# A change to a kernel

A Trainium2 kernel in raw Bass. Each change is traced through the code before it is run; then its result is given, and at the end why.

## The inputs

From the reference program:

~~~python
kernel_name = 'mk_gps_d2_gnn_r32_6c3144'
~~~

The reference program's inputs, by name, type and shape:

~~~text
x: float32 [3125, 256]
src: int32 [50000]
dst: int32 [50000]
edge_weight: float32 [50000]
L0_gnn_Ws: float32 [4, 256, 64]
L0_gnn_bs: float32 [4, 64]
L0_gnn_aw: float32 [4, 129]
L0_gnn_ab: float32 [4]
L0_mix_W_qkv: float32 [256, 768]
L0_mix_b_qkv: float32 [768]
L0_mix_W_out: float32 [256, 256]
L0_mix_b_out: float32 [256]
L0_ffn_gate_w: float32 [256, 16]
L0_ffn_gate_b: float32 [16]
L0_ffn_w1: float32 [16, 256, 512]
L0_ffn_b1: float32 [16, 512]
L0_ffn_w2: float32 [16, 512, 256]
L0_ffn_b2: float32 [16, 256]
L0_ffn_gamma: float32 [256]
L0_ffn_beta: float32 [256]
L1_gnn_W: float32 [256, 256]
L1_gnn_att_src: float32 [4, 64]
L1_gnn_att_dst: float32 [4, 64]
L1_gnn_bias: float32 [256]
L1_mix_w_norm1: float32 [256]
L1_mix_w_qkv: float32 [256, 768]
L1_mix_w_out: float32 [256, 256]
L1_mix_b_out: float32 [256]
L1_mix_w_norm2: float32 [256]
L1_ffn_Wr: float32 [256, 8]
L1_ffn_br: float32 [8]
L1_ffn_W1: float32 [8, 256, 512]
L1_ffn_b1: float32 [8, 512]
L1_ffn_W2: float32 [8, 512, 256]
L1_ffn_b2: float32 [8, 256]
L1_ffn_gamma: float32 [256]
L1_ffn_beta: float32 [256]
~~~

## The kernel

This version passes the check below. Parts that the changes do not touch are left out, as marked.

~~~python
from contextlib import ExitStack
import concourse.bass as bass
from concourse import mybir
F32 = mybir.dt.float32
I32 = mybir.dt.int32
U32 = mybir.dt.uint32
BF16 = mybir.dt.bfloat16
ALU = mybir.AluOpType
ACT = mybir.ActivationFunctionType
AX = mybir.AxisListType.X
P = 128
NN = 3125
# ... lines 13 to 18 left out
NE = 50000
# ... lines 20 to 24 left out
ROW = D + H
G0_SIZE = 2 * P
G0_BINS = TN
G0_N = (NE + G0_BINS * (G0_SIZE - 1)) // G0_SIZE
G0_TILES = 2 * G0_N
# ... lines 30 to 62 left out
    def done(self, ins):
        ins.then_inc(self.sem, 1)
        self.n += 1
        return ins
# ... lines 67 to 77 left out
def wait_alone(eng, sem, value):
    eng.wait_ge(sem, value)
    eng.nop(nofuse=True)
# ... lines 81 to 210 left out
        bank = self.ctx.enter_context(self.nc.psum_tensor(f"{self.stage}_{name}", [P, 512], dt))
# ... lines 212 to 221 left out
def stage_project0(nc, a, k):
    with ExitStack() as ctx:
# ... lines 224 to 462 left out
        def _(dve):
# ... lines 464 to 508 left out
            def slots_of_all_bins(g):
# ... lines 510 to 521 left out
                o.done(nc.vector.tensor_reduce(slot[:, g], wide[:].rearrange("p b c -> p c b"), AX, ALU.add))
# ... lines 523 to 533 left out
            group_bins(o, k["bin0"][:], column, reached, ps_vf, ps_qk, iota_g, G0_BINS, G0_N + 8, s_col, s_row, 0)
# ... lines 535 to 549 left out
            for c in range(DC):
                for j in range(2):
# ... lines 552 to 556 left out
                    o.done(nc.vector.tensor_reduce(wa[:, c, j, :], wprod[:].rearrange("p (h o) -> p h o", h=H),
                                                   AX, ALU.add))
            for j in range(2):
# ... lines 560 to 564 left out
                o.done(nc.vector.tensor_reduce(biasa[:, j, :], wprod[0:NP].rearrange("p (h o) -> p h o", h=H),
                                               AX, ALU.add))
# ... lines 567 to 572 left out
            def step(t, norm_ahead):
                o.enter(t, 3 + R1) if not isinstance(t, int) else None
# ... lines 575 to 594 left out
                o.leave(TN - 2) if not isinstance(t, int) else None
# ... lines 596 to 649 left out
        def _(pe):
# ... lines 651 to 655 left out
            turn_starts(nc, pe, start, ps_vf, ps_qk, reached, k["ident"], k["one"], G0_BINS, G0_N + 8, s_col, s_row, 0)
# ... lines 657 to 665 left out
            def project(t):
                wait_alone(pe, s_xTs, t + 1)
                if not (isinstance(t, int) and t == 0):
# ... lines 669 to 709 left out
                    last = mm(ps_mix[:, c, :], kvT[:, b, c * P:(c + 1) * P], wout[:, b, :], start=b == 0, stop=b == DC - 1)
            last.then_inc(s_kw, 1)
            pe.wait_ge(s_kws, 1)
            pe.sem_inc(s_mix, 1)
            with pe.Fori(0, TN) as t:
                wait_alone(pe, s_qv, t + 1)
                for j in range(2):
                    for c in range(DC):
                        last = nc.tensor.transpose(ps_T[:, j * DC + c, 0:NP], qv[:, j, c * P:(c + 1) * P], k["ident"][0:NP, 0:NP])
                last.then_inc(s_qvT, 1)
                wait_alone(pe, s_qvTs, t + 1)
                wait_alone(pe, s_mixd, t + 1)
                for j in range(2):
                    for c in range(DC):
                        last = mm(ps_mix[0:NP, j, :], qvT[:, j * DC + c, :], (kw if j == 0 else wout)[:, c, :], start=c == 0,
                                  stop=c == DC - 1)
                last.then_inc(s_mix, 1)
def stage_edges0(nc, a, k):
    with ExitStack() as ctx:
        m = Memory(nc, ctx, "e0")
        RING = 8
        PARTS = 3
        AHEAD = 3
        rec = m.sb("rec", [P, G0_TILES + 2 * AHEAD, 4])
        awb = m.sb("awb", [P, H, 2 * HD + 1])
        abb = m.sb("abb", [P, H])
        const = m.sb("const", [P, G0_TILES, H])
        index = rec[:, 0:G0_TILES, 0].bitcast(I32)
        rows = m.sb("rows", [P, 2 * RING, ROW])
        hot = m.sb("hot", [P, 2 * RING, NP])
        hotT = m.sb("hotT", [NP, 2, 2, P], BF16)
        score = m.sb("score", [P, 2, 2, H])
        state = m.sb("state", [NP, RING, ROW])
        acc = k["acc0"]
        GROUPS = G0_N + 8
        bins = m.sb("bins", [1, GROUPS])
        same = m.sb("same", [NP, GROUPS])
        pick = m.sb("pick", [G0_BINS, GROUPS])
        turned = m.sb("turned", [G0_BINS, H, NP])
        source = m.sb("source", [NP, GROUPS, H])
        source3 = m.sb("source3", [NP, GROUPS, PARTS, H], BF16)
        identb = m.sb("identb", [P, P], BF16)
        ps_T = [ctx.enter_context(nc.psum_tensor(f"e0_ps_T{i}", [P, 2, 512], BF16)) for i in range(2)]
        ps_A = m.banks("ps_A", 4)
        ps_E = [ps_A[:, n, ROW:ROW + 2 * PARTS * H].rearrange("p (a x) -> p a x", a=2) for n in range(4)]
        WIDE = G1_N + 1
        digits = m.sb("digits", [P, 7, PLANE_EDGES])
        lane, edge, high, low, key, slot, tile = [digits[:, n, :] for n in range(7)]
        tiles = m.sb("tiles", [P, WIDE])
        steps = m.sb("steps", [P, 2, WIDE + 1], BF16)
        marks = m.sb("marks", [P, 2, 2, P], BF16)
        s_in = m.sem("in")
        s_w1 = m.sem("expert_weights")
        s_const = m.sem("const_ready")
        s_bin = m.sem("blocks_spread")
        s_turn = m.sem("source_scores_turned")
        s_turnk = m.sem("source_scores_turned_kept")
        s_pick = m.sem("picks_ready")
        s_src = m.sem("source_scores_picked")
        s_srck = m.sem("source_parts_ready")
        s_keep = m.sem("sums_kept")
        s_a = m.sem("scalar_steps")
        s_idx = m.sem("index_staged")
        s_rows = [m.sem(f"rows{i}") for i in range(RING)]
        s_hot = m.sem("one_hot")
        s_T = m.sem("one_hot_T")
        s_Tk = m.sem("one_hot_T_kept")
        s_E = m.sem("source_scores")
        s_sc = m.sem("scores")
        s_w = m.sem("weights")
        s_wm = m.sem("weighted_rows")
        s_agg = m.sem("added_up")
        s_acc = m.sem("accumulated")
        s_v = m.sem("vector_steps")
        s_place = m.sem("place_steps")
        s_blank = m.sem("blank_operands")
        s_digits = m.sem("digits_ready")
        s_mark = m.sem("lane_marks")
        s_step = m.sem("tile_steps")
        s_col = m.sem("column_room")
        block = ctx.enter_context(nc.Block(no_gpsimd_drain=True))
        def column(i, q):
            return i * (RING // 2) + (q // 2 - RING // 2)
        def placing(i, q, odd):
            return i is not None and not isinstance(i, int) and q % 2 == odd
        @block.sync
        def _(sp):
            sp.dma_start(rec[:, 0:G0_TILES, :].rearrange("p t f -> p (t f)"),
                         k["sorted0"][0:P * G0_TILES, :].rearrange("(p t) f -> p (t f)", p=P)).then_inc(s_in, 16)
            sp.dma_start(awb[:].rearrange("p h o -> p (h o)"),
                         a["L0_gnn_aw"].rearrange("h o -> (h o)").partition_broadcast(P)).then_inc(s_in, 16)
            sp.dma_start(abb[:], a["L0_gnn_ab"].partition_broadcast(P)).then_inc(s_in, 16)
            for e in range(E0):
                load_weight(sp, k["w1"][:, e], a["L0_ffn_w1"][e], s_w1)
            sp.wait_ge(s_w1, 16 * E0)
        @block.gpsimd
        def _(pool):
            pool.wait_ge(s_idx, 1)
            for s in range(G0_N):
                if s >= RING:
                    wait_alone(pool, s_agg, s - RING + 1)
                for j in range(2):
                    pool.indirect_dma_start(
                        out=rows[:, s % RING * 2 + j, :], out_offset=None, in_=k["table"],
                        in_offset=bass.IndirectOffsetOnAxis(ap=rec[:, s * 2 + j, 0:1].bitcast(U32), axis=0)
                    ).then_inc(s_rows[s % RING], 16)
        def turns(eng, step, tail=()):
            for q in range(RING):
                step(q, q, 0)
            with eng.Fori(1, G0_N // RING) as i:
                for q in range(RING):
                    step(i * RING + q, q, i)
            for s in range(G0_N // RING * RING, G0_N):
                step(s, s % RING, s // RING)
            for s in tail:
                step(G0_N + s, (G0_N + s) % RING, None)
        @block.vector
        def _(dve):
            o = Order(dve, s_v)
            def one_hot(s, q):
                for j in range(2):
                    last = nc.vector.tensor_scalar(hot[:, q * 2 + j, :], k["iota"][:, 0:NP],
                                                   rec[:, bass.ds(s * 2 + j, 1), 1:2].rearrange("p a b -> p (a b)"), None, ALU.is_equal)
                last.then_inc(s_hot, 1)
# ... lines 834 to 842 stand in the diff
                o.settle()
                nc.vector.tensor_tensor(sc, sc, rows[:, q * 2:q * 2 + 2, D:], ALU.add).then_inc(s_sc, 1)
            def weigh(s, q):
                r = rows[:, q * 2:q * 2 + 2, 0:D].rearrange("p a (h c) -> p a h c", h=H)
                w = rows[:, q * 2:q * 2 + 2, D:].unsqueeze(3)
                dve.wait_ge(s_w, s + 1)
                nc.vector.tensor_tensor(r, r, spread(w, P, 2, H, HD), ALU.mult).then_inc(s_wm, 1)
            def accumulate(s, q):
                before = state[:, (q - 1) % RING, :]
                if not (isinstance(s, int) and s == 0):
                    dve.wait_ge(s_acc, s)
                wait_alone(dve, s_keep, s + 1)
                dve.wait_ge(s_agg, s + 1)
                nc.vector.scalar_tensor_tensor(state[:, q, :], before, same[:, bass.ds(s, 1)], ps_A[0:NP, q % 4, 0:ROW],
                                               ALU.mult, ALU.add).then_inc(s_acc, 1)
            def mark(c, q):
                wait_alone(dve, s_col, c + 1)
                at = bass.ds(c, 1)
                for n, digit in enumerate((high, low)):
                    last = v.tensor_scalar(marks[:, q // 2 % 2, n, :], k["iota"][:], lane[:, at], digit[:, at], ALU.is_equal, ALU.mult)
                last.then_inc(s_mark, 1)
            v = nc.vector
            v.memset(marks[:], 0.0).then_inc(s_blank, 1)
            v.memset(steps[:], 0.0).then_inc(s_blank, 1)
            dve.wait_ge(s_in, 48)
            v.tensor_copy(index, rec[:, 0:G0_TILES, 0]).then_inc(s_idx, 1)
            o.done(v.memset(state[:, RING - 1, :], 0.0))
            o.done(v.memset(same[:, 0:1], 0.0))
            v.tensor_copy(identb[:], k["ident"][:]).then_inc(s_pick, 1)
            v.tensor_copy(bins[:], k["bin0"][:]).then_inc(s_pick, 1)
            nc.vector.memset(k["all_sums"], 0.0).then_inc(s_const, 1)
            nc.vector.memset(rec[:, G0_TILES:, :], -1.0).then_inc(s_const, 1)
            for h in range(H):
                nc.vector.tensor_scalar(const[:, :, h], rec[:, 0:G0_TILES, 2], awb[:, h, 2 * HD:], abb[:, h:h + 1],
                                        ALU.mult, ALU.add).then_inc(s_const, 1)
            dve.wait_ge(s_const, 2 + H)
            for s in range(AHEAD):
                one_hot(s, s)
            dve.wait_ge(s_bin, 1)
            spread_bins = ps_A[:, 0, 0:GROUPS]
            v.tensor_scalar(pick[:], spread_bins[0:G0_BINS], k["number"][0:G0_BINS, :], None, ALU.is_equal).then_inc(s_pick, 1)
            o.done(v.tensor_copy(source[:, :, 0], spread_bins[0:NP]))
            o.settle()
            o.done(v.tensor_tensor(same[:, 1:], source[:, 1:, 0], source[:, 0:GROUPS - 1, 0], ALU.is_equal))
            o.settle()
            dve.wait_ge(s_src, 1)
            for h in range(H):
                o.done(v.tensor_copy(source[:, :, h], ps_A[0:NP, 2 + h // 2, h % 2 * GROUPS:(h % 2 + 1) * GROUPS]))
            o.settle()
            for n in range(PARTS):
                o.done(v.tensor_copy(source3[:, :, n, :], source[:]))
                o.settle()
                if n + 1 < PARTS:
                    o.done(v.tensor_tensor(source[:], source[:], source3[:, :, n, :], ALU.subtract))
                    o.settle()
            dve.sem_inc(s_srck, 1)
            peeled = o.n
            def step(s, q, i):
                first, over = i is not None and isinstance(i, int), i is None
                if first:
                    o.n = peeled + 2 * s
                elif not over and q == 0:
                    o.enter(i - 1, 2 * RING)
                if not (first and s < 1 or over and s > G0_N):
                    weigh(s - 1, (q - 1) % RING)
                if not over:
                    scores(s, q, i)
                    one_hot(s + AHEAD, (q + AHEAD) % RING)
                    if first and s == AHEAD:
                        places = Order(dve, s_place)
                        mine = slice(SCATTERS, SCATTERS + PLANE_EDGES)
                        number_tiles(places, tiles, k["iota"])
                        place_digits(places, k["row1"][:, mine], k["record1"][:, mine, :], lane, edge, high, low, key, slot, tile)
                        dve.sem_inc(s_digits, 1)
                    if placing(i, q, 0):
                        mark(column(i, q), q)
                if not (first and s < 3):
                    accumulate(s - 3, (q - 3) % RING)
                if not first and not over and q == RING - 1:
                    o.leave(G0_N // RING - 1)
            turns(dve, step, range(3))
        @block.scalar
        def _(act):
            def evacuate(s, q):
                act.wait_ge(s_T, s + 1)
                nc.scalar.activation(hotT[:, q % 2], ps_T[q % 2][0:NP, :, 0:P], ACT.Copy).then_inc(s_Tk, 1)
            def keep(s, q):
                block_of = act.value_load(k["bin0"][0:1, bass.ds(s, 1)], min_val=0, max_val=G0_BINS - 1)
                wait_alone(act, s_acc, s + 1)
                wait_alone(act, s_keep, s + RING)
                nc.scalar.activation(acc[:, bass.ds(block_of, 1), :].rearrange("p a d -> p (a d)"), state[:, q, :], ACT.Copy
                                     ).then_inc(s_keep, 1)
            def step(s, q, i):
                if i is not None:
                    act.wait_ge(s_sc, s + 1)
                    nc.scalar.activation(score[:, q % 2], score[:, q % 2], ACT.Relu, scale=1.0 / 20.0).then_inc(s_a, 1)
                    act.wait_ge(s_a, s + 1)
                    nc.scalar.activation(rows[:, q * 2:q * 2 + 2, D:], score[:, q % 2], ACT.Exp, scale=-1.0).then_inc(s_w, 1)
                    evacuate(s + 2, q)
                    if placing(i, q, 0):
                        c = column(i, q)
                        wait_alone(act, s_col, c + 1)
                        nc.scalar.activation(steps[:, q // 2 % 2, 0:WIDE], tiles[:], ACT.Sign, bias=edge[:, bass.ds(c, 1)]).then_inc(s_step, 1)
                if isinstance(s, int) and s == RING - 1:
                    act.wait_ge(s_digits, 1)
                if not (isinstance(i, int) and s < 4):
                    keep(s - 4, (q - 4) % RING)
            act.wait_ge(s_turn, 1)
            nc.scalar.activation(turned[:], ps_A[0:G0_BINS, 1, 0:H * NP].rearrange("p (h n) -> p h n", h=H), ACT.Copy).then_inc(s_turnk, 1)
            act.wait_ge(s_const, 2 + H)
            act.sem_inc(s_keep, RING)
            for s in range(2):
                evacuate(s, s)
            turns(act, step, range(4))
        @block.tensor
        def _(pe):
            def transpose(s, q):
                pe.wait_ge(s_hot, s + 1)
                for j in range(2):
                    halves = hot[:, q * 2 + j, :].bitcast(BF16).rearrange("p (n b) -> p n b", b=2)
                    last = nc.tensor.transpose(ps_T[q % 2][0:NP, j, 0:P], halves[:, :, 1], identb[:])
                last.then_inc(s_T, 1)
# ... lines 965 to 971 stand in the diff
            def add_up(s, q):
                pe.wait_ge(s_wm, s + 1)
                for j in range(2):
                    last = nc.tensor.matmul(ps_A[0:NP, q % 4, 0:ROW], hot[:, q * 2 + j, :], rows[:, q * 2 + j, :],
                                            start=j == 0, stop=j == 1)
                last.then_inc(s_agg, 1)
            def step(s, q, i):
                if i is not None:
                    source_scores(s + 1, (q + 1) % RING)
                    transpose(s + AHEAD, (q + AHEAD) % RING)
                if not (isinstance(i, int) and s < 1):
                    add_up(s - 1, (q - 1) % RING)
                if placing(i, q, 1):
                    c = column(i, q)
                    wait_alone(pe, s_mark, c + 1)
                    wait_alone(pe, s_step, c + 1)
                    for n in range(2):
                        last = nc.tensor.matmul(k["ps_plane"][n], marks[:, q // 2 % 2, n, :], steps[:, q // 2 % 2, 0:WIDE],
                                                start=False, stop=False, skip_group_check=True)
                    last.then_inc(s_col, 1)
            pe.wait_ge(s_blank, 2)
            for n in range(2):
                nc.tensor.matmul(k["ps_plane"][n], marks[:, n, 0, :], steps[:, n, 0:WIDE], start=True, stop=False, skip_group_check=True
                                 ).then_inc(s_col, 1)
            pe.wait_ge(s_pick, 2)
            nc.tensor.matmul(ps_A[:, 0, 0:GROUPS], k["one"][0:1, :], bins[:], start=True, stop=True).then_inc(s_bin, 1)
            for h in range(H):
                last = nc.tensor.transpose(ps_A[0:G0_BINS, 1, h * NP:(h + 1) * NP], k["a_src"][:, :, h], k["ident"][0:NP, 0:NP])
            last.then_inc(s_turn, 1)
            pe.wait_ge(s_turnk, 1)
            pe.wait_ge(s_pick, 3)
            for h in range(H):
                last = nc.tensor.matmul(ps_A[0:NP, 2 + h // 2, h % 2 * GROUPS:(h % 2 + 1) * GROUPS], turned[:, h, :], pick[:],
                                        start=True, stop=True)
            last.then_inc(s_src, 1)
            for s in range(2):
                transpose(s, s)
            pe.wait_ge(s_srck, 1)
            source_scores(0, 0)
            transpose(2, 2)
            turns(pe, step, range(1))
def stage_gate(nc, a, k):
    with ExitStack() as ctx:
        m = Memory(nc, ctx, "g")
        st = m.sb("st", [NP, TN, 6])
        mean = m.sb("mean", [NP, TN])
        rstd = m.sb("rstd", [NP, TN])
        tmp = m.sb("tmp", [NP, TN])
        xT = m.sb("xT", [P, TB, DC, NP])
        gw = m.sb("gw", [P, DC, E0])
        gb = m.sb("gb", [NP, E0])
        b1r = m.sb("b1r", [E0 * F0 // P, P])
        logit = m.sb("logit", [NP, TN, E0])
        pick = m.sb("pick", [NP, TN, E0])
        best = m.sb("best", [NP, TOPK, TN])
        which = m.sb("which", [NP, TOPK, TN])
        cnt = m.sb("cnt", [NP, E0])
        prefix = m.sb("prefix", [NP, E0])
        total = m.sb("total", [NP, E0])
        groups = m.sb("groups", [NP, E0])
        start = m.sb("start", [NP, E0])
        first = m.sb("first", [NP, E0])
        slot = m.sb("slot", [NP, TOPK * TN])
        mask = m.sb("mask", [NP, E0, TOPK * TN])
        running = m.sb("running", [NP, E0, TOPK * TN])
        ones = m.sb("ones", [NP, E0 * TOPK * TN])
        earlier = m.sb("earlier", [NP, E0])
        column = m.sb("column", [P, 1])
        reached = m.sb("reached", [P, X_N + 2])
        ps_T = m.banks("ps_T", 3)
        ps_L = m.ps("ps_L", [P, TB, E0])
        ps_rank = m.ps("ps_rank", [P, 2, E0])
        ps_b = m.ps("ps_b", [P, P])
        s_w = m.sem("weights")
        s_var = m.sem("variance")
        s_std = m.sem("std")
        s_xn = m.sem("normed")
        s_xT = m.sem("xT_made")
        s_xTk = m.sem("xT_kept")
        s_L = m.sem("logits")
        s_Lk = m.sem("logits_kept")
        s_b = m.sem("b1_turned")
        s_d = m.sem("difference")
        s_e = m.sem("exponential")
        s_cnt = m.sem("counted")
        s_base = m.sem("bases")
        s_col = m.sem("bin_starts")
        s_row = m.sem("bin_starts_turned")
        s_v = m.sem("vector_steps")
        block = ctx.enter_context(nc.Block(no_gpsimd_drain=True))
        @block.sync
        def _(sp):
            load_weight(sp, gw[:], a["L0_ffn_gate_w"], s_w)
# ... lines 1065 to 1081 left out
        def _(dve):
# ... lines 1083 to 1119 left out
            for r in range(TOPK):
                o.done(v.tensor_reduce(best[:, r, :], logit[:], AX, ALU.max))
# ... lines 1122 to 1126 left out
                o.done(v.tensor_reduce(which[:, r, :], pick[:], AX, ALU.min))
# ... lines 1128 to 1141 left out
            o.done(v.tensor_reduce(cnt[:], mask[:], AX, ALU.add))
# ... lines 1143 to 1167 left out
            o.done(v.tensor_reduce(slot[:], running[:].rearrange("p e n -> p n e"), AX, ALU.add))
# ... lines 1169 to 1192 left out
            nc.tensor.matmul(ps_rank[0:NP, 0, :], k["before"][0:NP, 0:NP], cnt[:], start=True, stop=True)
            nc.tensor.matmul(ps_rank[0:NP, 1, :], k["one"][0:NP, 0:NP], cnt[:], start=True, stop=True).then_inc(s_base, 1)
            turn_starts(nc, pe, start, ps_T[:, 0], ps_T[:, 1], reached, k["ident"], k["one"], E0, X_N + 2, s_col, s_row, 0)
def stage_experts(nc, a, k):
    with ExitStack() as ctx:
# ... lines 1198 to 1200 left out
        RING = 4
# ... lines 1202 to 1251 left out
        def before(s, last):
            return not isinstance(s, int) or s < last
        def after(s, first):
            return not isinstance(s, int) or s >= first
# ... lines 1256 to 1380 left out
        def _(pe):
# ... lines 1382 to 1409 left out
            def place(c, q, i):
                wait_alone(pe, s_mark, c + 1)
                wait_alone(pe, s_step, c + 1)
                for n in range(2):
                    last = nc.tensor.matmul(ps_v[n], marks[:, q % 2, n, :], steps[q % 2], start=False,
                                            stop=isinstance(c, int) and c == PLANE - 1, skip_group_check=True)
# ... lines 1416 to 1422 left out
def stage_project1(nc, a, k):
    with ExitStack() as ctx:
# ... lines 1425 to 1603 left out
        def _(dve):
# ... lines 1605 to 1717 left out
            for c in range(DC):
                for j in range(2):
# ... lines 1720 to 1722 left out
                    o.done(v.tensor_reduce(wa[:, c, j, :], wprod[:].rearrange("p (h o) -> p h o", h=H), AX, ALU.add))
# ... lines 1724 to 1743 left out
            v.tensor_reduce(least[:], score[:, :, 0:H].rearrange("p t h -> p h t"), AX, ALU.min).then_inc(s_l, 1)
            dve.wait_ge(s_lT, 1)
            o.done(v.tensor_reduce(least1[:], ps_T[0:H, 0, 0:NP], AX, ALU.min))
# ... lines 1747 to 1820 left out
def stage_edges1(nc, a, k):
    with ExitStack() as ctx:
        m = Memory(nc, ctx, "e1")
        TG = 8
        RING = 4
# ... lines 1826 to 1830 left out
        PARTS = [slice(0, G1_BINS // 2), slice(G1_BINS // 2, G1_BINS)]
# ... lines 1832 to 1853 left out
        hotT = k["room"][:, at:at + RING * TG * P // 2].bitcast(BF16).rearrange("p (j q e) -> p j q e", j=RING, q=TG)
# ... lines 1855 to 1894 left out
        s_hot = m.sem("one_hot")
# ... lines 1896 to 1905 left out
        s_agg = m.sem("added_up")
# ... lines 1907 to 1943 left out
        def known(i):
            return isinstance(i, int)
# ... lines 1946 to 1961 left out
        def _(sp):
# ... lines 1963 to 1970 left out
            for n, part in enumerate(PARTS):
# ... lines 1972 to 1974 left out
            sp.wait_ge(s_out, 16 * H * len(PARTS))
        @block.gpsimd
        def _(pool):
            for i in range(TURNS):
                j = (i - 1) % RING
                if i >= RING:
                    wait_alone(pool, s_agg, i - RING + 1)
# ... lines 1982 to 1987 left out
        def _(dve):
# ... lines 1989 to 1994 left out
            def one_hot(i, j):
                v.tensor_tensor(hot[:, j], spread(k["iota"][:, 0:B1].unsqueeze(1), P, TG, B1),
                                spread(rec[:, bass.ds(i * TG, TG), 1:2], P, TG, B1), ALU.is_equal).then_inc(s_hot, 1)
# ... lines 1998 to 2002 left out
            def scores(i, j):
                sc = score[:]
                wait_alone(dve, s_S, i + 1)
                o.done(v.tensor_reduce(found[:], ps_S.rearrange("p x (c h) -> p x h c", c=SPLIT), AX, ALU.add))
                to_and_top = found[:].rearrange("p (t a) h -> p t a h", a=2)
                o.settle()
                o.done(v.tensor_tensor(sc, rows[:, j, :, H * W1:], to_and_top[:, :, 0], ALU.add))
                o.settle()
                o.done(v.scalar_tensor_tensor(sc, sc, 0.2, sc, ALU.mult, ALU.max))
                o.settle()
                v.tensor_tensor(sc, sc, to_and_top[:, :, 1], ALU.subtract).then_inc(s_sc, 1)
            def ready_to_add(i, j):
# ... lines 2015 to 2018 left out
                wait_alone(dve, s_agg, i + 1)
# ... lines 2020 to 2033 left out
            def raise_tops(i, add):
# ... lines 2035 to 2037 left out
                o.done(v.tensor_reduce(most[:].rearrange("p (b t) -> p b t", b=2),
                                       ps_mT[:].rearrange("p b (t e) -> p b t e", t=HALF), AX, ALU.max))
# ... lines 2040 to 2115 left out
            one_hot(0, RING - 1)
# ... lines 2117 to 2141 left out
            def step(i, j, u):
# ... lines 2143 to 2152 left out
                if not over:
                    one_hot(i + 1, (j + 1) % RING)
# ... lines 2155 to 2179 left out
            for part in PARTS:
# ... lines 2181 to 2202 left out
        def _(act):
            def keep_hot(i, j):
                act.wait_ge(s_hT, i + 1)
                nc.scalar.activation(hotT[:, j], ps_hT[:], ACT.Copy).then_inc(s_hTk, 1)
# ... lines 2207 to 2254 left out
        def _(pe):
# ... lines 2256 to 2269 left out
            def add_up(i, j):
# ... lines 2271 to 2276 left out
                last.then_inc(s_agg, 1)
            def spread_to_edges(i, j):
                wait_alone(pe, s_spr, i + 1)
                wait_alone(pe, s_hTk, i + 1)
                for q in range(TG):
                    last = mm(ps_S[:, 2 * q:2 * q + 2, :].rearrange("p a x -> p (a x)"), hotT[:, j, q, :], spreads[:, q].rearrange("p a c h -> p (a c h)"),
# ... lines 2283 to 2331 left out
def stage_ffn1(nc, a, k, out):
    with ExitStack() as ctx:
# ... lines 2334 to 2524 left out
        def _(dve):
# ... lines 2526 to 2565 left out
            def softmax(n):
                o.done(v.tensor_reduce(norm[:], logit[:], AX, ALU.max))
# ... lines 2568 to 2570 left out
                o.done(v.tensor_reduce(norm[:], route[:], AX, ALU.add))
# ... lines 2572 to 2585 left out
            for r in range(TOPK):
                o.done(v.tensor_reduce(best[:, r:r + 1], route[:], AX, ALU.max))
# ... lines 2588 to 2592 left out
                o.done(v.tensor_reduce(which[:, r:r + 1], pick[:], AX, ALU.min))
# ... lines 2594 to 2721 left out
def build(nc, a, out):
    with ExitStack() as ctx:
# ... lines 2724 to 2728 left out
        k = {
# ... lines 2730 to 2738 left out
            "bin0": keep("bin0", [1, G0_N + 8], I32),
# ... lines 2740 to 2802 left out
~~~

## The check

Each version is built for the chip and then run in the instruction-level simulator with its race detector on. The run must end, and the outputs must be finite and agree with the reference within bounds. A version can fail by a data race, a semaphore race, a deadlock, NaN or inf, wrong values, a read of memory that it has not written, or a refusal by the build. The simulator fills memory that was never written with NaN and refuses most reads of bytes that still belong to an earlier tile.

## Change 1, to the kernel above

~~~diff
--- before.py
+++ after.py
@@ -834,9 +834,7 @@
             def scores(s, q, i):
                 sc = score[:, q % 2]
                 wait_alone(dve, s_E, s + 1)
-                if not (isinstance(s, int) and s < 2):
-                    wait_alone(dve, s_agg, s - 1)
-                o.done(nc.vector.tensor_reduce(sc, ps_E[(q - 2) % 4].rearrange("p a (c h) -> p a h c", c=PARTS), AX, ALU.add))
+                o.done(nc.vector.tensor_reduce(sc, ps_E[(q - 3) % 4].rearrange("p a (c h) -> p a h c", c=PARTS), AX, ALU.add))
                 o.settle()
                 o.done(nc.vector.tensor_tensor(sc, sc, const[:, bass.ds(s * 2, 2), :], ALU.add))
                 dve.wait_ge(s_rows[q], i * 32 + 32)
@@ -965,7 +963,7 @@
             def source_scores(s, q):
                 pe.wait_ge(s_Tk, s + 1)
                 for j in range(2):
-                    last = nc.tensor.matmul(ps_E[(q - 2) % 4][:, j, :], hotT[:, q % 2, j, :],
+                    last = nc.tensor.matmul(ps_E[(q - 3) % 4][:, j, :], hotT[:, q % 2, j, :],
                                             source3[:, bass.ds(s, 1), :, :].rearrange("p a c h -> p (a c h)"),
                                             start=True, stop=True)
                 last.then_inc(s_E, 1)
~~~

### Trace

1. Hunk 1, `scores`, Vector queue: the guarded `wait_alone(dve, s_agg, s - 1)` goes, and the PSUM read moves from `ps_E[(q - 2) % 4]` to `ps_E[(q - 3) % 4]`. Hunk 2, `source_scores`, TensorE queue: the matmul output moves the same way. Touched: the four `ps_A` banks and `s_agg`. No shape, count or SBUF index changes.

2. Bank map. `ps_E[n]` is columns ROW onward of `ps_A` bank n, and `add_up(s)` writes columns 0:ROW of bank s%4. Since RING is 8, q%4 equals s%4. `source_scores(s)`, called SS(s) below, used bank (s-2)%4 and now uses (s-3)%4. Both hunks agree: s=0 uses bank 1, s=3 uses bank 0, s=10 uses bank 3. The operands remain legal: matmul into PSUM, and a Vector reduce with one PSUM input.

3. Prologue. SS(0) now enters bank 1, where `turned` was read by ScalarE. TensorE passed `pe.wait_ge(s_turnk, 1)` before it. Banks 0, 2 and 3 were read by Vector before `dve.sem_inc(s_srck, 1)`, with `o.settle()` ahead of that. Closed.

4. Does the removed wait leave `scores(s)` colliding with `add_up`? Its bank is now shared with add_up(s-3) and add_up(s+1). TensorE step s-2 ends with add_up(s-3); step s-1 starts with SS(s). The Trainium skill's PSUM page says matmuls start and complete in program order, so `wait_alone(dve, s_E, s + 1)` covers add_up(s-3). At s=10, s_E=11 implies add_up(7) finished. add_up(s+1) needs s_wm s+2, from weigh(s+1) at Vector step s+2, after scores(s) was settled. Closed.

5. Next writer of the score columns: SS(s+4) waits s_Tk s+5. `evacuate(s + 2, q)` puts evacuate(s+4) in ScalarE step s+2, behind s_sc s+3. That follows scores(s). Closed.

6. Other users of the removed wait: at step s, one_hot(s+3) rewrites the slot of group s-5. s_E s+1 already covers add_up(s-3), hence add_up(s-5) and transpose(s-5). `rows` reuse has its own wait on the pool queue. The removed wait_alone has no `o.done`, so 2*RING per turn still counts two increments per step. No wait was added, so no cycle appears. Closed.

7. Does `start=True` in SS(s) destroy add_up(s-3), not yet accumulated? The PSUM page says that flag clears bits, not data, and the columns are disjoint. add_up(s-3) is already complete, so its values stay. Closed for values.

8. Does accumulate(s-3) overlap SS(s) in their shared bank? In a normal step s, Vector runs scores(s), with `wait_alone(dve, s_E, s + 1)`, before `accumulate(s - 3, ...)`. SS(s) has therefore finished. At s=3: SS(3) and accumulate(0), both bank 0, ordered by s_E=4. Steady steps close on the line in `scores`.

9. Last trip. G0_N is 220 if TN is 25 (56375//256); the argument needs only the symbol. TensorE guards SS only by `if i is not None`, so step 219 issues SS(220), bank (220-3)%4 = 1. Its `source3` index 220 is inside GROUPS=228. On Vector, `turns(dve, step, range(3))` makes step 220 with i=None: `if not over` skips scores(220), so nothing waits for s_E=221.

10. Step 220 on Vector does weigh(219), then accumulate(217), which reads `ps_A[0:NP, 1, 0:ROW]`. Its waits are s_acc 217, s_keep 218 and s_agg 218. s_agg 218 means add_up(217), issued at TensorE step 218, finished. SS(220) is issued after that, at step 219, before add_up(218). None of these waits covers it.

11. Can another wait cover it? weigh(219) waits s_w 220, from Exp(219), behind s_sc 220, which needs SS(219) only. ScalarE reaches Exp(219) after evacuate(220), which needs transpose(220) from step 217. evacuate(221) comes after Exp(219). In these static tail steps `placing` is false, so no `mark` waits on s_col. In the old map SS(220) shared a bank with add_up(218), so accumulate(218) was covered by s_agg 219. Nothing now orders SS(220) with accumulate(217).

12. Consequence: a TensorE write and a Vector read touch bank 1 on shared partitions. The PSUM page makes two engines on one bank and quadrant a collision even at disjoint columns. SS(220) usually has its inputs early, so the overlap is possible rather than certain in time, yet no ordering exists.

13. Forecast: steady turns are sound, and values would likely agree. The fault met is the unordered pair in the tail, SS(G0_N) against accumulate(G0_N-3), a PSUM bank conflict for the race detector. The remaining doubt is whether the detector reports disjoint columns without overlap in time.

Verdict before the run: it fails with a data race (chance of passing: 30 in 100).

### Result

The version failed with a data race.

~~~text
PsumBankConflict: PSUM bank conflict (core 0): DVE READ(e0_ps_A) and the earlier PE WRITE(e0_ps_A) both use PSUM bank 5, partitions 0-31, and nothing orders them: the earlier instruction is PE instruction #2061 and engine DVE is only synchronized with PE instructions through #2059.
Prior Instruction I-5922 :  PE Matmult out=[dt.float32@e0_ps_A_set+784:[[2048, 128], [1, 12]]] in=[dt.bfloat16@e0_source3_set+2640:[[2736, 125], [1, 12]], dt.bfloat16@e0_hotT_set+128:[[512, 125], [1, 128]]] start_tensor_calc=True stop_tensor_calc=True tile_size=(128, 128) tile_position=(0, 0)  update:S[e0_source_scores]++1
Current Instruction I-4954 : DVE TensorScalarPtr wait:S[e0_added_up]>=218 out=[dt.float32@e0_state_set+260:[[2080, 125], [1, 260]]] in=[dt.float32@e0_state_set:[[2080, 125], [1, 260]], dt.float32@e0_same_set+217:[[228, 125], [1, 1]], dt.float32@e0_ps_A_set+512:[[2048, 125], [1, 260]]] op0=AluOpType.mult reverse0=False op1=AluOpType.add reverse1=False apply_transpose=False is_tensor_scalar_addr=False is_scalar_tensor_tensor=True is_tensor_tensor_scan=False negate_second_output=False  update:S[e0_accumulated]++1
~~~

## Trying a fix

Trace steps 9 to 11 found this pair. PE #2061 is the j=1 matmul of SS(220): `e0_source3_set+2640` is 220*12, and `e0_ps_A_set+784` is 512+260+12. The DVE instruction waiting `S[e0_added_up]>=218` is accumulate(217). SS(220) has no reader, so the repair should not issue it. Its s_Tk wait also protects transpose(222), equally unused, which must go too.

~~~diff
--- before.py
+++ after.py
@@ -975,5 +975,5 @@
                 last.then_inc(s_agg, 1)
             def step(s, q, i):
-                if i is not None:
+                if i is not None and not (isinstance(s, int) and s == G0_N - 1):
                     source_scores(s + 1, (q + 1) % RING)
                     transpose(s + AHEAD, (q + AHEAD) % RING)
~~~

At step 219 TensorE now issues only add_up(218), so bank 1 has no writer left beside accumulate(217). The counts hold: scores(219) needs s_E 220, and evacuate(221) needs s_T 222 from transpose(221) at step 218. add_up(218) and add_up(219) keep their s_wm waits, which follow accumulate(214) and accumulate(215). The risk is a hidden order fault in the steady turns, judged small. Chance of passing: 88 in 100.

The patched version passed the check.

The simulator's check found no unordered pair in the patched version, which was not run on a chip. The patch cures the fault and gives up only two unread results, `source_scores(220)` and `transpose(222)`. The guard needs the last step outside the Fori, as 220 with RING 8 gives. Unused work stays: `one_hot` for 220 to 222, and `transpose` and `evacuate` for 220 and 221.

## Why change 1 failed

The deciding rule, from the message and the Trainium skill's PSUM page, is that two engines may not share a bank and quadrant unordered, even at disjoint columns.

In steady steps the `s_E` wait in `scores` gave the order. In the tail the old map did: `accumulate(218)` came after `add_up(218)`, which is issued behind the extra matmuls.

On a chip, overlap in time would raise an error and could corrupt the read. Overlap looks uncommon here; not run.

The trace in hindsight. The forecast was right, and by the real cause. Steps 9 to 11 decided it, and they hold.

Step 9 took TN = 25 from left-out lines and made 220 conditional on it; the +2640 offset confirms 220. Step 4 says that TensorE step s-2 ends with `add_up(s-3)`; where `placing` is true the plane matmuls follow it, and the order it argues from still holds. Step 12's "usually has its inputs early" is a timing guess, not run. The doubt in step 13 is settled: the checker reports a read of columns 0 to 259 against a write starting at column 272 of the same bank, with no order between them. The pass of the patched version fits this cause.

To carry over. When a PSUM bank rotation in a software pipeline is shifted, check the lookahead writes past the last group. The consumer whose wait ordered the bank in steady steps may not exist there. Before dropping such a write, check what else its own wait protected.
